# A change to a kernel

A Trainium2 kernel in raw Bass. Each change is traced through the code before it is run; then its result is given, and at the end why.

## The inputs

From the reference program:

~~~python
kernel_name = 'mk_gnn_resnorm_d4_gnn_r8_4f521a'
~~~

The reference program's inputs, by name, type and shape:

~~~text
x: float32 [12500, 64]
src: int32 [200000]
dst: int32 [200000]
edge_attr_16: float32 [200000, 16]
edge_attr_64: float32 [200000, 64]
L0_gnn_W_edge: float32 [16, 1]
L0_gnn_b_edge: float32 [1]
L0_gnn_W_node: float32 [64, 64]
L0_gnn_b_node: float32 [64]
L1_gnn_W_filter: float32 [64, 192]
L1_gnn_b_filter: float32 [64]
L1_gnn_gamma_filter: float32 [64]
L1_gnn_beta_filter: float32 [64]
L1_gnn_W_core: float32 [64, 192]
L1_gnn_b_core: float32 [64]
L1_gnn_gamma_core: float32 [64]
L1_gnn_beta_core: float32 [64]
L2_gnn_W: float32 [64, 64]
L2_gnn_a: float32 [128]
L3_gnn_W1: float32 [64, 64]
L3_gnn_b1: float32 [64]
L3_gnn_W2: float32 [64, 64]
L3_gnn_b2: float32 [64]
~~~

## The kernel

This version passes the check below. Parts that the changes do not touch are left out, as marked.

~~~python
from collections import namedtuple
from contextlib import ExitStack
import concourse.bass as bass
from concourse import mybir
ALU = mybir.AluOpType
ACT = mybir.ActivationFunctionType
AX = mybir.AxisListType
F32 = mybir.dt.float32
BF16 = mybir.dt.bfloat16
I32 = mybir.dt.int32
P = 128
N = 12500
E = 200000
D = 64
K16 = 16
W = -(-N // P)
NP = W * P
FULL_W = N // P
TAIL_N = N - FULL_W * P
T = -(-E // P)
FULL_T = E // P
HALF = E - FULL_T * P
TB = -(-T // P)
TAIL_T = FULL_T - (TB - 1) * P
G = 8
PAIR = 2 * G
S = -(-(T + W - 1) // P) * P
SB = S // P
ITER = S // PAIR
SPAD = S + 2 * PAIR
CH = S // 4
NOWHERE = 1 << 20
TRASH = NP
SROWS = NP + P
LANES = 4
WPC = 7
CHUNKS = W // WPC
D1 = D + 1
D2 = D + 2
ZEROS = 195
BIG = 2.0 ** 100
EPS = 1e-5
assert SB == TB and CHUNKS * WPC == W and CHUNKS % 2 == 0 and ITER % 2 == 0 and ITER * PAIR == S and CH <= 512 and SROWS * D1 // P % ZEROS == 0
def build(nc, x, src, dst, ea16, ea64, w_edge, b_edge, w_node, b_node,
          w_filter, b_filter, gamma_f, beta_f, w_core, b_core, gamma_c, beta_c,
          w_att, a_att, w1, b1, w2, b2, out):
    with ExitStack() as ctx:
        def sb(name, shape, dt=F32):
            return ctx.enter_context(nc.sbuf_tensor(name, shape, dt))
        def sem(name):
            return ctx.enter_context(nc.semaphore(name))
        def dram(name, shape, dt=F32):
            return nc.dram_tensor(name, shape, dt, kind="Internal").ap()
        lane_tab = [dram(f"lane_tab{k}", (SROWS, D1)) for k in range(LANES)]
        src_tab = dram("src_tab", (NP, 2 * D))
        att_tab = dram("att_tab", (NP, D2))
        gcn_tab = [dram(f"gcn_tab{k}", (NP, D)) for k in range(2)]
# ... lines 58 to 71 left out
        buf_b = sb("buf_b", [P, 2, G, 2 * D])
        buf_c = sb("buf_c", [P, 2, G, 2 * D])
        buf_d = sb("buf_d", [P, 2, G, 2 * D])
        rows = sb("rows", [P, 2, G, D2])
# ... lines 76 to 88 left out
        ident = sb("ident", [P, P])
# ... lines 90 to 92 left out
        ids = sb("ids", [P, TB])
# ... lines 94 to 127 left out
        xs = [aux_flat[:, xs_at + k * WPC * D:xs_at + (k + 1) * WPC * D].rearrange("p (w f) -> p w f", f=D) for k in range(2)]
        xt = [aux_flat[0:D, xt_at + k * WPC * P:xt_at + (k + 1) * WPC * P] for k in range(2)]
        ps = ctx.enter_context(nc.psum_tensor("ps", [P, 8, 512], F32))
        def region(k, n):
            return ps[:, k // 4, (k % 4) * P:(k % 4) * P + n]
        ps_flat = ps[:, :, :].rearrange("p a b -> p (a b)")
        def regions(bank, n):
            return ps[:, bank:bank + 2, :].rearrange("p c (k f) -> p (c k) f", f=P)[:, :, 0:n]
        def by_bank(ap):
            return ap.rearrange("p (k c) f -> p c k f", c=2)
# ... lines 138 to 142 left out
        t_row = aux[:, :, :].rearrange("p a b -> p (a b)")[:, TB * P:TB * P + S]
# ... lines 144 to 148 left out
        EB = P * K16
        sel = tab_flat[:, 0:TB * CH].rearrange("p (b s) -> p b s", s=CH)
        x_flat = tab_flat
        tab_d = tab_flat[:, 0:W * D].rearrange("p (w f) -> p w f", f=D)
        scratch = tab_flat[:, W * D:2 * W * D].rearrange("p (w f) -> p w f", f=D)
        stage = buf_a[:, :, :, :].rearrange("p a b c -> p (a b) c")
        NAMES = """pool_turn consts_made iotas_made tiles_clean tiles_loaded weights_loaded bias_loaded x_clean x_loaded
            ea_loaded0 ea_loaded1 ea_clean dve key_ready keyrow_made tcol_ready trow_made trow_copied sel_made sel_used steps_made gate_lin gate_done
            wt_made wt_copied wa_made fill_ready fill0 fill1 fill2 fill3
            node_in node_xs node_xt node_xtc node_out node_evac stage_full stage_free tab_stored
            l0_src l0_srow l0_og l0_s l0_idxf l0_b l0_bc l0_out l0_outc l0_sfree l0_done l0_dve lanes_done lane_in0 lane_in1 lane_in2 lane_in3 lane_again
            l1_idx l1_gfree l1_o l1_t l1_tc l1_ys l1_y l1_sq l1_yv l1_s1 l1_s2 l1_yfree l1_ybank e_turn e0 e1 e2 e3 ys0 ys1 l1_got0 l1_got1
            stat_done bn_ready bn_made bn_copied
            lb_y0 lb_y1 lb_y2 lb_y3 lb_z lb_zfree lb_o lb_min bn_rows lb_exp lb_dve lb_msg lb_made lb_out lb_accfree lb_acc
            ln_var ln_std
            l2_idx l2_got0 l2_got1 l2_nm l2_mask l2_max l2_maskfree l2_mx l2_hst0 l2_hst1 l2_hfree
            mx_done l2b_h0 l2b_h1 l2b_h2 l2b_h3 l2b_hfree l2b_o l2b_t l2b_tc l2b_s l2b_arg l2b_exp l2b_dve l2b_ow l2b_o32 l2b_out l2b_accfree l2b_acc
            elu_in elu_out gcn_in0 gcn_in1 gcn_st0 gcn_st1
# ... lines 167 to 175 left out
        def bc(ap, shape):
            return ap.to_broadcast(shape)
        def step_slice(t, g):
            return t[:, bass.ds(g * G, G)]
        def step_col(t, g, u):
            return t[:, bass.ds(g * G + u, 1)]
        def load8(engine, table, g, top):
            _, v = nc.values_load_multi_w_load_instructions(
                table[:, bass.ds(g * G, G)], engines=(engine,), min_val=0, max_val=top,
                skip_runtime_bounds_check_because="the table's entries are clamped to it")
            return v
        def load1(engine, table, g, top):
            _, v = nc.values_load_multi_w_load_instructions(
                table[:, bass.ds(g * G, 1)], engines=(engine,), min_val=0, max_val=top,
                skip_runtime_bounds_check_because="the table's entries are clamped to it")
            return v[0]
        def one_hot(engine, to, g):
            return engine.tensor_tensor(to, bc(iota[:, :].unsqueeze(1), [P, G, P]),
                                        bc(step_slice(dst_s, g).unsqueeze(2), [P, G, P]), ALU.is_equal)
        def window(t, w, n, start=0):
            return t[:, bass.ds(w, 1), start:start + n].rearrange("p a b -> p (a b)")
        block = ctx.enter_context(nc.Block())
        WN, WC, WF, WA = 0, D, 4 * D, 7 * D
        TN, TS, TE, TA, T1 = 0, D, 5 * D, 7 * D, 7 * D + D2
        a2 = sb("a2", [D, 2])
        w12 = sb("w12", [D, 2, D])
        @block.sync
        def _(sp):
            sp.wait_ge(s.tiles_clean, 2)
            body = (TB - 1) * P * P
            for tile, arr in ((src_t, src), (dst_t, dst)):
                sp.dma_start(tile[:, 0:TB - 1, :], arr[0:body].rearrange("(b t e) -> t b e", t=P, e=P)).then_inc(s.tiles_loaded, 16)
                sp.dma_start(tile[0:TAIL_T, TB - 1, :],
                             arr[body:FULL_T * P].rearrange("(t e) -> t e", e=P)).then_inc(s.tiles_loaded, 16)
                sp.dma_start(tile[TAIL_T:TAIL_T + 1, TB - 1, P - HALF:P],
                             arr[FULL_T * P:E].rearrange("(a e) -> a e", a=1)).then_inc(s.tiles_loaded, 16)
            sp.dma_start(we_bc[:, :], w_edge.rearrange("k a -> (a k)").partition_broadcast(P)).then_inc(s.weights_loaded, 16)
            sp.dma_start(be_c[:, :], b_edge.partition_broadcast(P)).then_inc(s.weights_loaded, 16)
            def load_ea(b, slot, done):
                view = x_flat[:, slot * EB:(slot + 1) * EB]
                if b < TB - 1:
                    sp.dma_start(view, ea16[b * P * P:(b + 1) * P * P, :].rearrange("(t e) k -> t (e k)", e=P)).then_inc(done, 16)
                else:
                    sp.dma_start(view[0:TAIL_T, :], ea16[b * P * P:FULL_T * P, :].rearrange("(t e) k -> t (e k)", e=P)).then_inc(done, 16)
                    sp.dma_start(view[TAIL_T:TAIL_T + 1, (P - HALF) * K16:EB],
                                 ea16[FULL_T * P:E, :].rearrange("(a e) k -> a (e k)", a=1)).then_inc(done, 16)
            for b in range(6):
                load_ea(b, b, s.ea_loaded0)
            sp.dma_start(wsm[0:D, WN:WN + D], w_node).then_inc(s.weights_loaded, 16)
            sp.dma_start(wsm[0:D, WC:WC + 3 * D], w_core).then_inc(s.weights_loaded, 16)
            sp.dma_start(wsm[0:D, WF:WF + 3 * D], w_filter).then_inc(s.weights_loaded, 16)
            sp.dma_start(wsm[0:D, WA:WA + D], w_att).then_inc(s.weights_loaded, 16)
            with nc.allow_non_contiguous_dma(reason="128 single elements, once"):
                sp.dma_start(a2[:, :], a_att.rearrange("(k d) -> d k", k=2)).then_inc(s.weights_loaded, 16)
            sp.dma_start(w12[:, 0, :], w1).then_inc(s.weights_loaded, 16)
            sp.dma_start(w12[:, 1, :], w2).then_inc(s.weights_loaded, 16)
            sp.dma_start(bias0[:, :], b_node.partition_broadcast(P)).then_inc(s.bias_loaded, 16)
            sp.dma_start(bias_d[:, 0:D], b_core.partition_broadcast(P)).then_inc(s.bias_loaded, 16)
            sp.dma_start(bias_d[:, D:2 * D], b_filter.partition_broadcast(P)).then_inc(s.bias_loaded, 16)
            sp.dma_start(bias3[:, 0, :], b1.partition_broadcast(P)).then_inc(s.bias_loaded, 16)
            sp.dma_start(bias3[:, 1, :], b2.partition_broadcast(P)).then_inc(s.bias_loaded, 16)
            for k, (gam, half) in enumerate(((gamma_c, 0), (gamma_f, 1), (beta_c, 0), (beta_f, 1))):
                sp.dma_start(bn_col[half * D:half * D + D, 2 + k // 2:3 + k // 2], gam.rearrange("(d a) -> d a", a=1)).then_inc(s.bias_loaded, 16)
            sp.wait_ge(s.x_clean, 1)
            sp.dma_start(x_n[:, 0:FULL_W, :], x[0:FULL_W * P, :].rearrange("(w p) f -> p w f", p=P)).then_inc(s.x_loaded, 16)
            sp.dma_start(x_n[0:TAIL_N, FULL_W, :], x[FULL_W * P:N, :]).then_inc(s.x_loaded, 16)
            for part, n in ((1, 6), (2, 1)):
                sp.wait_ge(s.ea_clean, part)
                for b in range(n):
                    load_ea(6 * part + b, b, s.ea_loaded1)
            sp.wait_ge(s.lanes_done, 1)
            def lane_rows(k):
                return lane_tab[k][0:NP, :].rearrange("(p w) f -> p w f", p=P)
            tab_l = tab_flat[:, 0:W * D1].rearrange("p (w f) -> p w f", f=D1)
            for k, to in ((0, acc[:, :, :]), (1, aux[:, :, :]), (2, tab_l)):
                sp.dma_start(to, lane_rows(k)).then_inc(lane_in[k], 16)
            sp.wait_ge(s.lane_again, 1)
            sp.dma_start(aux[:, :, :], lane_rows(3)).then_inc(lane_in[3], 16)
            def store_tab(table, n, base):
                with sp.Fori(0, CHUNKS // 2) as i:
                    for k in range(2):
                        c = i * 2 + k
                        sp.wait_ge(s.stage_full, c + (base + 1))
                        sp.dma_start(table.rearrange("(p w) f -> p w f", p=P)[:, bass.ds(c * WPC, WPC), :],
                                     stage[:, WPC * k:WPC * (k + 1), 0:n]).then_inc(s.tab_stored, 16)
                        sp.wait_ge(s.tab_stored, c * 16 + (base + 1) * 16)
                        sp.sem_inc(s.stage_free, 1)
            store_tab(src_tab, 2 * D, 0)
            y_out = [s.ys0, s.ys1]
            def load_edges(g, q):
                starts = load8(mybir.EngineType.SP, row_s, g, E - P)
                for u in range(G):
                    sp.dma_start(ea_s[:, q, u, :], ea64[bass.ds(starts[u], P), :]).then_inc(e_in[q], 16)
            def l1_pair(i, half, first):
                for b in range(2):
                    g = i * 2 + b
                    sp.wait_ge(s.l1_t, g + 1)
                    sp.sem_inc(s.e_turn, 1)
                    load_edges(g + 4, 2 * half + b)
                if not first:
                    for b in range(2):
                        sp.wait_ge(y_out[b], i * 16)
                        sp.sem_inc(s.l1_yfree, 1)
                for b in range(2):
                    g = i * 2 + b
                    sp.wait_ge(s.l1_y, g + 1)
                    sp.dma_start(y_stash[bass.ds(g, 1), :, :].rearrange("a p f -> (a p) f"),
                                 buf_c[:, b, :, :].rearrange("p u f -> p (u f)")).then_inc(y_out[b], 16)
# ... lines 284 to 295 left out
            with sp.Fori(0, ITER // 2) as i:
                for q in range(4):
                    g = i * 4 + q
                    sp.wait_ge(s.lb_zfree, g + 1)
                    sp.dma_start(y_buf[:, q, :, :].rearrange("p u f -> p (u f)"),
                                 y_stash[bass.ds(g, 1), :, :].rearrange("a p f -> (a p) f")).then_inc(y_in[q], 16)
            store_tab(att_tab, D2, CHUNKS)
            got, h_out = [s.l2_got0, s.l2_got1], [s.l2_hst0, s.l2_hst1]
            with sp.Fori(0, ITER) as i:
                for b in range(2):
                    sp.wait_ge(got[b], i * (G * 16) + G * 16)
                    sp.dma_start(h_stash[bass.ds(i * 2 + b, 1), :, :].rearrange("a p f -> (a p) f"),
                                 rows[:, b, :, :].rearrange("p u f -> p (u f)")).then_inc(h_out[b], 16)
                    sp.wait_ge(h_out[b], i * 16 + 16)
                    sp.sem_inc(s.e_turn, 1)
                    sp.wait_ge(s.l2_mask, i * 2 + b + 1)
                    sp.sem_inc(s.l2_hfree, 1)
            with sp.Fori(0, ITER // 2) as i:
                for q in range(4):
                    g = i * 4 + q
                    sp.wait_ge(s.l2b_hfree, g + 1)
                    sp.dma_start(l2b_h[q // 2][:, q % 2, :, :].rearrange("p u f -> p (u f)"),
                                 h_stash[bass.ds(g, 1), :, :].rearrange("a p f -> (a p) f")).then_inc(h_in[q], 16)
            for k, (ready, stored) in enumerate(((s.gcn_in0, s.gcn_st0), (s.gcn_in1, s.gcn_st1))):
                sp.wait_ge(ready, 1)
                sp.dma_start(gcn_tab[k].rearrange("(p w) f -> p w f", p=P), tab_d).then_inc(stored, 16)
            sp.wait_ge(s.result_ready, 1)
            sp.dma_start(out[0:FULL_W * P, :].rearrange("(w p) f -> p w f", p=P), x_n[:, 0:FULL_W, :]).then_inc(s.result_stored, 16)
# ... lines 324 to 326 left out
        def _(pool):
            pool.memset(zeros[:, :], 0.0).then_inc(s.fill_ready, 1)
            pool.memset(src_t, 0).then_inc(s.tiles_clean, 1)
            pool.memset(dst_t, NOWHERE).then_inc(s.tiles_clean, 1)
            pool.iota(step_i, [[1, S]], base=0, channel_multiplier=0).then_inc(s.iotas_made, 1)
            pool.iota(scr_i[:, 0:TB], [[P, TB]], base=0, channel_multiplier=1).then_inc(s.iotas_made, 1)
            pool.memset(x_n[:, FULL_W, :], 0.0).then_inc(s.x_clean, 1)
            pool.wait_ge(s.fill_ready, 1)
            runs = SROWS * D1 // P // ZEROS
            for k in range(LANES):
                pool.dma_start(lane_tab[k].rearrange("(p r) f -> p (r f)", p=P).rearrange("p (a z) -> p a z", z=ZEROS),
                               bc(zeros[:, :].unsqueeze(1), [P, runs, ZEROS])).then_inc(fill[k], 16)
            with pool.Fori(0, ITER) as i:
                for b in range(2):
                    g = i * 2 + b
                    pool.wait_ge(s.l0_outc, g + 3)
                    pool.sem_inc(s.pool_turn, 1)
                    for u in range(G):
                        k = u % LANES
                        pool.wait_ge(fill[k], i * 64 + (16 + 32 * b + 16 * (u // LANES)))
                        pool.sem_inc(s.l0_done if u == LANES - 1 else s.pool_turn, 1)
                        pool.indirect_dma_start(lane_tab[k][:, :], bass.IndirectOffsetOnAxis(ap=idx[:, b, u:u + 1], axis=0),
                                                rows[:, b, u, 0:D1], None, compute_op=ALU.add).then_inc(fill[k], 16)
            for k in range(LANES):
                pool.wait_ge(fill[k], 16 + 64 * ITER)
            pool.sem_inc(s.lanes_done, 1)
            def gathers(table, n, to, idx_ready, turn, free, got):
                with pool.Fori(0, ITER) as i:
                    for b in range(2):
                        pool.wait_ge(idx_ready, i * 2 + b + 1)
                        pool.sem_inc(turn, 1)
                        pool.wait_ge(free, i * 2 + b + 1)
                        pool.sem_inc(turn, 1)
                        for u in range(G):
                            pool.indirect_dma_start(to[:, b, u, 0:n], None, table[:, :],
                                                    bass.IndirectOffsetOnAxis(ap=idx[:, b, u:u + 1], axis=0)).then_inc(got[b], 16)
            pool.wait_ge(s.tab_stored, CHUNKS * 16)
            gathers(src_tab, 2 * D, buf_b, s.l1_idx, s.pool_turn, s.l1_gfree, [s.l1_got0, s.l1_got1])
            pool.wait_ge(s.bn_rows, 1)
            pool.sem_inc(s.lb_zfree, 4)
            with pool.Fori(0, ITER // 2) as i:
                for q in range(4):
                    g = i * 4 + q
                    z = z_buf[:, q, :, :]
                    pool.wait_ge(y_in[q], i * 16 + 16)
                    pool.sem_inc(s.pool_turn, 1)
                    pool.wait_ge(s.lb_made, g + 1)
                    pool.tensor_tensor(z, y_buf[:, q, :, :], bc(bn[:, 0:1, :], [P, G, 2 * D]), ALU.mult).then_inc(s.lb_z, 1)
                    pool.wait_ge(s.lb_z, g * 2 + 1)
                    pool.sem_inc(s.lb_zfree, 1)
                    pool.tensor_tensor(z, z, bc(bn[:, 1:2, :], [P, G, 2 * D]), ALU.add).then_inc(s.lb_z, 1)
            pool.wait_ge(s.tab_stored, 2 * CHUNKS * 16)
            gathers(att_tab, D2, rows, s.l2_idx, s.pool_turn, s.l2_hfree, [s.l2_got0, s.l2_got1])
            pool.wait_ge(s.gcn_st0, 16)
            gathers(gcn_tab[0], D, rows, s.g0_idx, s.pool_turn, s.g0_gfree, [s.g0_got0, s.g0_got1])
            pool.wait_ge(s.gcn_st1, 16)
            gathers(gcn_tab[1], D, rows, s.g1_idx, s.pool_turn, s.g1_gfree, [s.g1_got0, s.g1_got1])
        @block.scalar
        def _(act):
            act.wait_ge(s.weights_loaded, 16 * 9)
            act.wait_ge(s.gate_lin, 1)
            act.activation(gate_t, gate_t, ACT.Sigmoid, bias=be_c[:, 0:1]).then_inc(s.gate_done, 1)
            act.wait_ge(s.wt_made, 1)
            act.activation(wt[:, 0:7 * D], ps[:, 6, 0:7 * D], ACT.Copy).then_inc(s.wt_copied, 1)
            act.activation(wt[0:D, TA:TA + D], wsm[0:D, WA:WA + D], ACT.Copy).then_inc(s.wt_copied, 1)
            act.activation(xt[1][0:D, 0:D], ps[0:D, 7, 0:D], ACT.Copy).then_inc(s.wt_copied, 1)
            act.wait_ge(s.wa_made, 1)
            act.activation(wt[0:D, TA + D:TA + D2], ps[0:D, 7, D:D2], ACT.Copy).then_inc(s.wt_copied, 1)
            def node_copies(base, view):
                def x_copy(c, k):
                    act.activation(xs[k], view[:, bass.ds(c * WPC, WPC), :], ACT.Copy).then_inc(s.node_xs, 1)
                def xt_copy(c, k):
                    act.wait_ge(s.node_xt, c + (base + 1))
                    act.wait_ge(s.node_out, c + (base + 1))
                    act.activation(xt[k], ps[0:D, 2 * k:2 * k + 2, :].rearrange("p a b -> p (a b)")[:, 0:WPC * P],
                                   ACT.Copy).then_inc(s.node_xtc, 1)
# ... lines 403 to 412 left out
            def l0_gates_copy(g, b):
                act.wait_ge(s.l0_b, g + 1)
                act.activation(buf_d[:, b, :, :], regions(2 * b, P), ACT.Copy).then_inc(s.l0_bc, 1)
            def l0_rows_copy(g, b):
                act.wait_ge(s.l0_out, g + 1)
                act.wait_ge(s.l0_idxf, g + 1)
                act.wait_ge(s.l0_done, g + 1)
                act.activation(idx[:, b, :], idxf[:, b, :], ACT.Copy)
                act.activation(rows[:, b, :, 0:D1], regions(4 + 2 * b, D1), ACT.Copy).then_inc(s.l0_outc, 1)
            l0_gates_copy(0, 0)
            with act.Fori(0, ITER - 1) as i:
# ... lines 424 to 430 left out
            def std(n):
                act.wait_ge(s.ln_var, n)
                act.activation(col_b[:, :], col_a[:, :], ACT.Sqrt).then_inc(s.ln_std, 1)
            def indices(ready, got):
                for b in range(2):
                    act.activation(idx[:, b, :], src_s[:, b * G:b * G + G], ACT.Copy).then_inc(ready, 1)
            def next_indices(i, b, ready, got):
                act.wait_ge(got[b], i * (G * 16) + G * 16)
                act.activation(idx[:, b, :], src_s[:, bass.ds(i * PAIR + (PAIR + b * G), G)], ACT.Copy).then_inc(ready, 1)
            std(1)
            act.wait_ge(s.node_in, 3)
# ... lines 442 to 444 left out
            def l1_copies(g, b):
                act.wait_ge(s.l1_t, g + 1)
                act.activation(buf_d[:, b, :, :].rearrange("p u f -> p (u f)"), ps[:, b, :].bitcast(BF16), ACT.Copy)
                act.activation(buf_a[:, b, 0:4, :].rearrange("p u f -> p (u f)"), ps[:, 2 + b, :], ACT.Copy).then_inc(s.l1_tc, 1)
            for b in range(2):
                l1_copies(b, b)
            with act.Fori(0, ITER) as i:
                for b in range(2):
                    l1_copies(i * 2 + (b + 2), b)
                for b in range(2):
                    next_indices(i, b, s.l1_idx, got)
                    act.wait_ge(s.l1_yv, i * 2 + b + 1)
                    act.wait_ge(s.l1_s2, i * 2 + b + 1)
                    act.activation(sq[:, b, :, :], yv[:, b, :, :], ACT.Square).then_inc(s.l1_sq, 1)
            act.wait_ge(s.bn_ready, 1)
            act.activation(bn_col[:, 7:8], bn_col[:, 6:7], ACT.Sqrt).then_inc(s.bn_made, 1)
# ... lines 461 to 472 left out
            node_copies(2 * CHUNKS, x_n)
            act.wait_ge(s.l1_idx, 2 * ITER + 2)
            got = [s.l2_got0, s.l2_got1]
            indices(s.l2_idx, got)
# ... lines 477 to 479 left out
            def l2b_copies(i, half):
                for b in range(2):
                    act.wait_ge(s.l2b_t, i * 2 + (b + 1))
                    act.activation(ot_b[:, b, :, :].rearrange("p u f -> p (u f)"), ps[:, b, :].bitcast(BF16), ACT.Copy).then_inc(s.l2b_tc, 1)
            def l2b_hots(i, half, later):
                for b in range(2):
                    if later:
                        act.wait_ge(s.l2b_out, i * 2 + (b - 1))
                    act.activation(l2b_hot[half][:, b, :, :], ob4[:, 2 * half + b, :, :], ACT.Copy).then_inc(s.l2b_o32, 1)
            def l2b_turn(i, half, later):
                act.wait_ge(s.l2b_arg, i + 1)
                act.activation(ex[:, :, :], tmp_c[:, 2:4, :], ACT.Exp).then_inc(s.l2b_exp, 1)
                l2b_copies(i + 1, 1 - half)
                l2b_hots(i + 1, 1 - half, later)
# ... lines 494 to 505 left out
            std(4)
            act.wait_ge(s.l2_idx, 2 * ITER + 2)
            got = [s.g0_got0, s.g0_got1]
            indices(s.g0_idx, got)
# ... lines 510 to 513 left out
            node_copies(3 * CHUNKS, tab_d)
            act.wait_ge(s.g0_idx, 2 * ITER + 2)
            got = [s.g1_got0, s.g1_got1]
            indices(s.g1_idx, got)
# ... lines 518 to 524 left out
        def _(pe):
            pe.wait_ge(s.consts_made, 1)
            pe.wait_ge(s.key_ready, 1)
            for b in range(TB):
                last = pe.matmul(region(b, P), bc(key[:, b:b + 1], [P, P]), ident[:, :], start=True, stop=True)
            last.then_inc(s.keyrow_made, 1)
            pe.wait_ge(s.weights_loaded, 16 * 9)
            i64 = ident[0:D, 0:D]
            wps = ps[:, 6, :]
# ... lines 534 to 536 left out
            for at, frm in ((TN, WN), (TS, WC + D), (TS + D, WF + D), (TS + 2 * D, WC), (TS + 3 * D, WF),
                            (TE, WC + 2 * D), (TE + D, WF + 2 * D)):
                pe.matmul(wps[D:P, at:at + D], wsm[0:D, frm:frm + D], i64, start=True, stop=True)
            pe.matmul(ps[0:D, 7, 0:D], wsm[0:D, WA:WA + D], i64, start=True, stop=True).then_inc(s.wt_made, 1)
            pe.wait_ge(s.wt_copied, 3)
            pe.matmul(ps[0:D, 7, D:D2], xt[1][0:D, 0:D], a2[:, :], start=True, stop=True).then_inc(s.wa_made, 1)
            pe.wait_ge(s.wt_copied, 4)
            pe.wait_ge(s.tcol_ready, 1)
            for b in range(SB):
                last = pe.matmul(region(16 + b, P), bc(t_col[:, b:b + 1], [P, P]), ident[:, :], start=True, stop=True)
            last.then_inc(s.trow_made, 1)
            pe.wait_ge(s.trow_copied, 1)
            pe.wait_ge(s.gate_done, 1)
            with pe.Fori(0, 4) as c:
                pe.wait_ge(s.sel_made, c + 1)
                for k, t in enumerate((src_f, dst_f, gate_t)):
                    for b in range(TB):
                        last = pe.matmul(ps[:, k, 0:CH], t[:, b, :], sel[:, b, :], start=(b == 0), stop=(b == TB - 1))
                last.then_inc(s.sel_used, 1)
            pe.sem_inc(s.node_out, 2)
            def node_product(base, rhs, n, per_bank):
                def transposes(c, k):
                    pe.wait_ge(s.node_xs, c + (base + 1))
                    for w in range(WPC):
                        last = pe.matmul(region(8 * k + w, P)[0:D, :], xs[k][:, w, :], ident[:, :], start=True, stop=True)
                    last.then_inc(s.node_xt, 1)
                def products(c, k):
                    pe.wait_ge(s.node_xtc, c + (base + 1))
                    pe.wait_ge(s.node_evac, c + (base + (1 if per_bank == 4 else 2)))
                    bank = 4 + (2 * k if per_bank == 4 else 0)
                    for w in range(WPC):
                        at = (w % per_bank) * (512 // per_bank)
                        last = pe.matmul(ps[:, bank + w // per_bank, at:at + n], xt[k][:, w * P:w * P + P], rhs, start=True, stop=True)
                    last.then_inc(s.node_out, 1)
                transposes(0, 0)
                with pe.Fori(0, CHUNKS // 2 - 1) as i:
                    for k in range(2):
                        transposes(i * 2 + (k + 1), 1 - k)
                        products(i * 2 + k, k)
                transposes(CHUNKS - 1, 1)
                for k in range(2):
                    products(CHUNKS - 2 + k, k)
# ... lines 579 to 583 left out
            def l0_rows(g, b):
                pe.wait_ge(s.l0_src, g + 1)
                pe.wait_ge(s.l0_bc, g + 1)
                for u in range(G):
                    last = pe.matmul(region(8 * b + u, P), bc(srcg[:, b, u:u + 1], [P, P]), ident[:, :], start=True, stop=True)
                last.then_inc(s.l0_srow, 1)
            def l0_gates(g, b):
                pe.wait_ge(s.l0_og, g + 1)
                pe.wait_ge(s.l0_s, g + 1)
                for u in range(G):
                    last = pe.matmul(region(8 * b + u, P), buf_a[:, b, u, :], buf_b[:, b, u, :], start=True, stop=True)
                last.then_inc(s.l0_b, 1)
            def l0_sums(g, b):
                ws = load8(mybir.EngineType.PE, win_s, g, W - 1)
                pe.wait_ge(s.l0_bc, g + 3)
                pe.wait_ge(s.l0_outc, g + 1)
                for u in range(G):
                    o = 16 + 8 * b + u
                    pe.matmul(region(o, D1)[:, D:D1], buf_b[:, b, u, :], step_col(valid_s, g, u), start=True, stop=True)
                    last = pe.matmul(region(o, D), buf_d[:, b, u, :], window(tab, ws[u], D), start=True, stop=True)
                last.then_inc(s.l0_out, 1)
                pe.sem_inc(s.l0_sfree, 1)
            def l0_next(g, b):
                l0_rows(g, b)
                l0_sums(g - 1, 1 - b)
                l0_gates(g, b)
# ... lines 610 to 619 left out
            def l1_transposes(turn, q, g):
                b = q % 2
                pe.wait_ge(e_in[q], turn * (G * 16) + G * 16)
                pe.wait_ge(s.l1_o, g + 1)
                ob_ps = ps[:, b, :].bitcast(BF16)
                for u in range(G):
                    pe.transpose(ob_ps[:, u * P:u * P + P], ob[:, b, u, :], ident_b[:, :])
                for u in range(G // 2):
                    last = pe.transpose(ps[:, 2 + b, u * P:u * P + P],
                                        ea_s[:, q, 2 * u:2 * u + 2, :].rearrange("p a f -> p (a f)"), ident[:, :])
                last.then_inc(s.l1_t, 1)
            for b in range(2):
                l1_transposes(0, b, b)
            with pe.Fori(0, ITER // 2) as i:
                for half in range(2):
                    for b in range(2):
                        g = i * 4 + (2 * half + b)
                        ws = load8(mybir.EngineType.PE, win_s, g, W - 1)
                        pe.wait_ge(s.l1_tc, g + 1)
                        pe.wait_ge(s.l1_ybank, g + 1)
                        for u in range(G):
# ... lines 641 to 656 left out
            def add_group(left, right, g, b, bank, n):
                for c in range(2):
                    pe.matmul(ps[:, bank + c, :].rearrange("p (k f) -> p k f", f=P)[:, :, 0:n], zero_b[:, :],
                              bc(ident_b[:, 0:n].unsqueeze(1), [P, 4, n]), start=True, stop=False, skip_group_check=True)
                rel = load8(mybir.EngineType.PE, rel_s, g, (G - 1) * P)
                for u in range(G):
                    last = pe.matmul(ps_flat[:, bass.ds(rel[u] + bank * 512, n)], left[:, b, u, :], right[:, b, u, 0:n],
                                     start=False, stop=True, skip_group_check=True)
                return last
            def aggregate(left, right, n, left_ready, right_ready, free, done):
                with pe.Fori(0, ITER) as i:
                    for b in range(2):
                        g = i * 2 + b
                        pe.wait_ge(left_ready, g + 1)
                        pe.wait_ge(right_ready[b], i * (G * 16) + G * 16)
                        pe.wait_ge(free, g + 1)
                        add_group(left, right, g, b, 2 * b, n).then_inc(done, 1)
# ... lines 674 to 694 left out
            def l2b_transposes(g, q):
                pe.wait_ge(s.l2b_o, g + 1)
                for u in range(G):
                    last = pe.transpose(ps[:, q % 2, :].bitcast(BF16)[:, u * P:u * P + P], ob4[:, q, u, :], ident_b[:, :])
                last.then_inc(s.l2b_t, 1)
            def l2b_targets(g, b):
                ws = load8(mybir.EngineType.PE, win_s, g, W - 1)
                pe.wait_ge(s.l2b_tc, g + 1)
                for u in range(G):
                    last = pe.matmul(ps[:, 2, 6 * (b * G + u):6 * (b * G + u) + 6], ot_b[:, b, u, :], window(sums_b, ws[u], 6), start=True, stop=True)
                last.then_inc(s.l2b_s, 1)
            def l2b_sums(g, half, b):
                pe.wait_ge(s.l2b_o32, g + 1)
                pe.wait_ge(s.l2b_ow, g + 1)
                pe.wait_ge(s.l2b_accfree, g + 1)
                add_group(l2b_hot[half], l2b_rows[half], g, b, 4 + 2 * b, D1).then_inc(s.l2b_out, 1)
            def l2b_turn(i, half):
                for b in range(2):
                    l2b_transposes(i * 2 + (b + 2), 2 * (1 - half) + b)
                l2b_sums(i * 2, half, 0)
                for b in range(2):
                    l2b_targets(i * 2 + (b + 2), b)
                l2b_sums(i * 2 + 1, half, 1)
# ... lines 718 to 734 left out
        def _(dve):
            count = [0]
            def link(ins):
                count[0] += 1
                ins.then_inc(s.dve, 1)
                dve.wait_ge(s.dve, count[0])
            dve.wait_ge(s.iotas_made, 2)
            link(dve.tensor_copy(step_f, step_i))
            link(dve.tensor_copy(ids[:, :], scr_i[:, 0:TB]))
# ... lines 744 to 755 left out
            dve.sem_inc(s.consts_made, 1)
            dve.wait_ge(s.tiles_loaded, 96)
            link(dve.tensor_copy(src_f, src_t))
            link(dve.tensor_scalar(src_t, src_t, P.bit_length() - 1, None, ALU.arith_shift_right))
# ... lines 760 to 766 left out
            link(dve.tensor_copy(key[:, :], last_i[:, :]))
            dve.tensor_tensor(key[:, :], key[:, :], ids[:, :], ALU.add).then_inc(s.key_ready, 1)
            dve.wait_ge(s.keyrow_made, 1)
            key_row = ps[:, 0:4, :].rearrange("p a b -> p (a b)")[:, 0:TB * P]
            for c in range(SB):
                link(dve.tensor_scalar(junk, key_row, ids[:, c:c + 1], None, ALU.is_lt, ALU.add, accum_out=t_col[:, c:c + 1]))
            dve.sem_inc(s.tcol_ready, 1)
            dve.wait_ge(s.weights_loaded, 16 * 9)
            def gate_block(b, slot):
                v = x_flat[:, slot * EB:(slot + 1) * EB].rearrange("p (e k) -> p e k", k=K16)
                link(dve.tensor_tensor(v, v, bc(we_bc[:, :].unsqueeze(1), [P, P, K16]), ALU.mult))
                link(dve.tensor_reduce(gate_t[:, b, :], v, AX.X, ALU.add))
            dve.wait_ge(s.ea_loaded0, 16 * 6)
            for b in range(6):
                gate_block(b, b)
            dve.sem_inc(s.ea_clean, 1)
            dve.wait_ge(s.ea_loaded1, 16 * 6)
            for b in range(6):
                gate_block(6 + b, b)
            link(dve.memset(x_flat[:, 0:EB], 0.0))
            dve.sem_inc(s.ea_clean, 1)
            dve.wait_ge(s.ea_loaded1, 16 * 8)
            gate_block(12, 0)
            dve.sem_inc(s.gate_lin, 1)
            dve.wait_ge(s.trow_made, 1)
            trow_ps = ps[:, 4:8, :].rearrange("p a b -> p (a b)")[:, 0:S]
            link(dve.tensor_copy(t_row, trow_ps))
            link(dve.tensor_tensor(w_row, step_f, t_row, ALU.subtract))
            link(dve.tensor_scalar(win_s[:, 0:S], w_row[0:1, :], float(W - 1), None, ALU.min))
            link(dve.tensor_scalar(row_s[:, 0:S], t_row[32:33, :], float(P), float(E - P), ALU.mult, ALU.min))
            link(dve.tensor_scalar(junk, w_row, float(W - 1), float(P), ALU.min, ALU.mult))
            w_grp = junk.rearrange("p (a u) -> p a u", u=G)
            link(dve.tensor_tensor(rel_s[:, 0:S].rearrange("p (a u) -> p a u", u=G), w_grp[64:65],
                                   bc(w_grp[64:65, :, 0:1], [1, S // G, G]), ALU.subtract))
            dve.sem_inc(s.trow_copied, 1)
            dve.sem_inc(s.sel_used, 1)
            with dve.Fori(0, 4) as c:
                at = bass.ds(c * CH, CH)
                for b in range(TB):
                    last = dve.tensor_scalar(sel[:, b, :], t_row[:, at], ids[:, b:b + 1], None, ALU.is_equal)
                last.then_inc(s.sel_made, 1)
                dve.wait_ge(s.sel_used, c + 2)
                dve.tensor_copy(src_s[:, at], ps[:, 0, 0:CH])
                dve.scalar_tensor_tensor(dst_s[:, at], w_row[:, at], -float(P), ps[:, 1, 0:CH], ALU.mult, ALU.add)
                dve.tensor_copy(gate_s[:, at], ps[:, 2, 0:CH]).then_inc(s.steps_made, 1)
                dve.wait_ge(s.steps_made, c + 1)
            link(dve.tensor_scalar(valid_s[:, 0:S], dst_s[:, 0:S], 0.0, None, ALU.is_ge))
            link(dve.scalar_tensor_tensor(valid_s[:, 0:S], dst_s[:, 0:S], float(P), valid_s[:, 0:S], ALU.is_lt, ALU.mult))
            dve.wait_ge(s.bias_loaded, 16 * 9)
            dve.wait_ge(s.x_loaded, 32)
            dve.wait_ge(s.wt_copied, 4)
            dve.sem_inc(s.node_in, 1)
            def products(per_bank, k0, k1, k):
                n = 512 // per_bank
                b0 = 4 + (2 * k if per_bank == 4 else 0) + k0 // per_bank
                return ps[:, b0:b0 + 1, 0:(k1 - k0) * n].rearrange("p a (w f) -> p (a w) f", f=n)
            def chunks(base, evacuate):
                with dve.Fori(0, CHUNKS // 2) as i:
                    for k in range(2):
                        dve.wait_ge(s.node_out, i * 2 + (base + k + 3))
                        evacuate(i * 2 + k, k)
                dve.wait_ge(s.node_evac, base + CHUNKS + 2)
            def to_tab0(c, k):
                for k0, k1 in ((0, 4), (4, 7)):
                    last = dve.tensor_tensor(tab[:, bass.ds(c * WPC + k0, k1 - k0), 0:D], products(4, k0, k1, k)[:, :, 0:D],
                                             bc(bias0[:, :].unsqueeze(1), [P, k1 - k0, D]), ALU.add)
                last.then_inc(s.node_evac, 1)
# ... lines 834 to 839 left out
            with dve.Fori(0, ITER) as i:
                for b in range(2):
# ... lines 842 to 849 left out
                    dve.tensor_tensor(buf_b[:, b, :, :], regions(2 * b, P), bc(srcg[:, b, :].unsqueeze(2), [P, G, P]),
                                      ALU.is_equal).then_inc(s.l0_s, 1)
                    dve.wait_ge(s.l0_s, g + 1)
                    k = 0
                    def chain(ins):
                        nonlocal k
                        k += 1
                        ins.then_inc(s.l0_dve, 1)
                        dve.wait_ge(s.l0_dve, i * (2 * KL0) + (b * KL0 + k))
# ... lines 859 to 866 left out
            def norm(t, n):
                link(dve.tensor_reduce(col_a[:, :], t, AX.X, ALU.add))
                link(dve.tensor_scalar(col_a[:, :], col_a[:, :], 1.0 / D, None, ALU.mult))
                link(dve.tensor_tensor(t, t, bc(col_a[:, :].unsqueeze(2), [P, W, D]), ALU.subtract))
                link(dve.tensor_tensor(scratch, t, t, ALU.mult))
                link(dve.tensor_reduce(col_a[:, :], scratch, AX.X, ALU.add))
                dve.tensor_scalar(col_a[:, :], col_a[:, :], 1.0 / D, EPS, ALU.mult, ALU.add).then_inc(s.ln_var, 1)
                dve.wait_ge(s.ln_std, n)
                link(dve.reciprocal(col_b[:, :], col_b[:, :]))
                link(dve.tensor_tensor(x_n[:, :, :], t, bc(col_b[:, :].unsqueeze(2), [P, W, D]), ALU.mult))
# ... lines 877 to 894 left out
            def to_src_tab(c, k):
                dve.wait_ge(s.stage_free, c + 1)
                for k0 in range(0, WPC, 2):
                    k1 = min(k0 + 2, WPC)
                    pr = products(2, k0, k1, k)
                    last_stage = dve.tensor_copy(stage[:, WPC * k + k0:WPC * k + k1, :], pr[:, :, 0:2 * D])
                    last = dve.tensor_tensor(tab[:, bass.ds(c * WPC + k0, k1 - k0), :], pr[:, :, 2 * D:4 * D],
                                             bc(bias_d[:, :].unsqueeze(1), [P, k1 - k0, 2 * D]), ALU.add)
                last_stage.then_inc(s.stage_full, 1)
                last.then_inc(s.node_evac, 1)
# ... lines 905 to 958 left out
            def add_windows(g, bank, w0, n, order):
                a = acc_w[:, bass.ds(w0, G), 0:n]
                dve.wait_ge(order, g + 1)
                return dve.tensor_tensor(a, a, regions(bank, n), ALU.add).then_inc(order, 1)
# ... lines 963 to 969 left out
            def lb_add(g, q):
                w0 = load1(mybir.EngineType.DVE, win_s, g, W - 1)
                dve.wait_ge(s.lb_out, g + 1)
                add_windows(g, 2 * q, w0, D1, s.lb_acc)
                dve.wait_ge(s.lb_acc, g + 2)
                dve.sem_inc(s.lb_accfree, 1)
# ... lines 976 to 1011 left out
            def to_att_tab(c, k):
                dve.wait_ge(s.stage_free, c + (CHUNKS + 1))
                for k0, k1 in ((0, 4), (4, 7)):
                    pr = products(4, k0, k1, k)
                    to = stage[:, WPC * k + k0:WPC * k + k1, :]
                    dve.tensor_copy(to[:, :, 0:D], pr[:, :, 0:D])
                    last_stage = dve.tensor_copy(to[:, :, D1:D2], pr[:, :, D:D1])
                    last = dve.tensor_copy(sums[:, bass.ds(c * WPC + k0, k1 - k0), 0:1], pr[:, :, D1:D2])
                last_stage.then_inc(s.stage_full, 1)
                last.then_inc(s.node_evac, 1)
# ... lines 1022 to 1062 left out
                def chain(ins):
                    nonlocal k
                    k += 1
                    ins.then_inc(s.l2b_dve, 1)
                    dve.wait_ge(s.l2b_dve, i * KL2 + k)
# ... lines 1068 to 1080 left out
            def l2b_add(g, b):
                w0 = load1(mybir.EngineType.DVE, win_s, g, W - 1)
                dve.wait_ge(s.l2b_out, g + 3)
                add_windows(g, 4 + 2 * b, w0, D1, s.l2b_acc)
                dve.wait_ge(s.l2b_acc, g + 2)
                dve.sem_inc(s.l2b_accfree, 1)
# ... lines 1087 to 1129 left out
            def to_acc(c, k, conv):
                for k0, k1 in ((0, 4), (4, 7)):
                    last = dve.tensor_tensor(acc[:, bass.ds(c * WPC + k0, k1 - k0), 0:D], products(4, k0, k1, k)[:, :, 0:D],
                                             bc(bias3[:, conv:conv + 1, :], [P, k1 - k0, D]), ALU.add)
                last.then_inc(s.node_evac, 1)
# ... lines 1135 to 1167 left out
_INS = ['x', 'src', 'dst', 'edge_attr_16', 'edge_attr_64', 'L0_gnn_W_edge', 'L0_gnn_b_edge', 'L0_gnn_W_node', 'L0_gnn_b_node',
# ... lines 1169 to 1171 left out
def kernel(**inputs):
# ... lines 1173 to 1178 left out
    for name in _INS:
        a = _np.ascontiguousarray(inputs[name])
        arrays[f"in_{name}_dram"] = a
        args.append(nc.dram_tensor(f"in_{name}_dram", a.shape, _mybir.dt.from_np(a.dtype), kind="ExternalInput").ap())
    out = nc.dram_tensor("out_dram", (N, D), _mybir.dt.float32, kind="ExternalOutput").ap()
# ... lines 1184 to 1187 left out
~~~

## The check

Each version is built for the chip and then run in the instruction-level simulator with its race detector on. The run must end, and the outputs must be finite and agree with the reference within bounds. A version can fail by a data race, a semaphore race, a deadlock, NaN or inf, wrong values, a read of memory that it has not written, or a refusal by the build. The simulator fills memory that was never written with NaN and refuses most reads of bytes that still belong to an earlier tile.

## Change 1, to the kernel above

~~~diff
--- before.py
+++ after.py
@@ -28,7 +28,8 @@
 SB = S // P
 ITER = S // PAIR
 SPAD = S + 2 * PAIR
-CH = S // 4
+CHUNKS_S = 4
+CH = S // CHUNKS_S
 NOWHERE = 1 << 20
 TRASH = NP
 SROWS = NP + P
@@ -194,6 +195,9 @@
                                         bc(step_slice(dst_s, g).unsqueeze(2), [P, G, P]), ALU.is_equal)
         def window(t, w, n, start=0):
             return t[:, bass.ds(w, 1), start:start + n].rearrange("p a b -> p (a b)")
+        def blocks_of(c):
+            first, last = max(c * CH - (W - 1), 0), c * CH + CH - 1
+            return range(first // P, last // P + 1)
         block = ctx.enter_context(nc.Block())
         WN, WC, WF, WA = 0, D, 4 * D, 7 * D
         TN, TS, TE, TA, T1 = 0, D, 5 * D, 7 * D, 7 * D + D2
@@ -239,10 +243,12 @@
             sp.wait_ge(s.x_clean, 1)
             sp.dma_start(x_n[:, 0:FULL_W, :], x[0:FULL_W * P, :].rearrange("(w p) f -> p w f", p=P)).then_inc(s.x_loaded, 16)
             sp.dma_start(x_n[0:TAIL_N, FULL_W, :], x[FULL_W * P:N, :]).then_inc(s.x_loaded, 16)
-            for part, n in ((1, 6), (2, 1)):
-                sp.wait_ge(s.ea_clean, part)
-                for b in range(n):
-                    load_ea(6 * part + b, b, s.ea_loaded1)
+            for half in range(2):
+                sp.wait_ge(s.ea_clean, half + 1)
+                for b in range(3):
+                    load_ea(6 + 3 * half + b, 3 * half + b, s.ea_loaded1)
+            sp.wait_ge(s.ea_clean, 3)
+            load_ea(12, 0, s.ea_loaded1)
             sp.wait_ge(s.lanes_done, 1)
             def lane_rows(k):
                 return lane_tab[k][0:NP, :].rearrange("(p w) f -> p w f", p=P)
@@ -547,18 +553,19 @@
             last.then_inc(s.trow_made, 1)
             pe.wait_ge(s.trow_copied, 1)
             pe.wait_ge(s.gate_done, 1)
-            with pe.Fori(0, 4) as c:
+            for c in range(CHUNKS_S):
+                blocks = blocks_of(c)
                 pe.wait_ge(s.sel_made, c + 1)
                 for k, t in enumerate((src_f, dst_f, gate_t)):
-                    for b in range(TB):
-                        last = pe.matmul(ps[:, k, 0:CH], t[:, b, :], sel[:, b, :], start=(b == 0), stop=(b == TB - 1))
+                    for n, b in enumerate(blocks):
+                        last = pe.matmul(ps[:, k, 0:CH], t[:, b, :], sel[:, n, :], start=(n == 0), stop=(n == len(blocks) - 1))
                 last.then_inc(s.sel_used, 1)
             pe.sem_inc(s.node_out, 2)
             def node_product(base, rhs, n, per_bank):
                 def transposes(c, k):
                     pe.wait_ge(s.node_xs, c + (base + 1))
                     for w in range(WPC):
-                        last = pe.matmul(region(8 * k + w, P)[0:D, :], xs[k][:, w, :], ident[:, :], start=True, stop=True)
+                        last = pe.transpose(region(8 * k + w, P)[0:D, :], xs[k][:, w, :], ident[:, :])
                     last.then_inc(s.node_xt, 1)
                 def products(c, k):
                     pe.wait_ge(s.node_xtc, c + (base + 1))
@@ -779,12 +786,16 @@
             dve.wait_ge(s.ea_loaded0, 16 * 6)
             for b in range(6):
                 gate_block(b, b)
-            dve.sem_inc(s.ea_clean, 1)
-            dve.wait_ge(s.ea_loaded1, 16 * 6)
-            for b in range(6):
+                if b % 3 == 2:
+                    dve.sem_inc(s.ea_clean, 1)
+            dve.wait_ge(s.ea_loaded1, 16 * 3)
+            for b in range(3):
                 gate_block(6 + b, b)
             link(dve.memset(x_flat[:, 0:EB], 0.0))
             dve.sem_inc(s.ea_clean, 1)
+            dve.wait_ge(s.ea_loaded1, 16 * 6)
+            for b in range(3, 6):
+                gate_block(6 + b, b)
             dve.wait_ge(s.ea_loaded1, 16 * 8)
             gate_block(12, 0)
             dve.sem_inc(s.gate_lin, 1)
@@ -800,10 +811,10 @@
                                    bc(w_grp[64:65, :, 0:1], [1, S // G, G]), ALU.subtract))
             dve.sem_inc(s.trow_copied, 1)
             dve.sem_inc(s.sel_used, 1)
-            with dve.Fori(0, 4) as c:
-                at = bass.ds(c * CH, CH)
-                for b in range(TB):
-                    last = dve.tensor_scalar(sel[:, b, :], t_row[:, at], ids[:, b:b + 1], None, ALU.is_equal)
+            for c in range(CHUNKS_S):
+                at = slice(c * CH, (c + 1) * CH)
+                for n, b in enumerate(blocks_of(c)):
+                    last = dve.tensor_scalar(sel[:, n, :], t_row[:, at], ids[:, b:b + 1], None, ALU.is_equal)
                 last.then_inc(s.sel_made, 1)
                 dve.wait_ge(s.sel_used, c + 2)
                 dve.tensor_copy(src_s[:, at], ps[:, 0, 0:CH])
~~~

### Trace

1. The diff, hunk by hunk.
 - Constants: `CHUNKS_S = 4`, and `CH = S // CHUNKS_S` has the same value.
 - `blocks_of(c)`: new helper that gives a range of tile blocks.
 - SP: attribute loads 6..11 become two batches of three (`x_flat` slots 0-2, then 3-5), gated by `ea_clean` 1 and 2. Load 12 goes to slot 0 after `ea_clean` 3. All increment `ea_loaded1`.
 - PE: selection loop unrolled over c, fewer blocks, `sel[:, n, :]`, PSUM banks 0-2.
 - PE: `node_product` transposes use `pe.transpose` with `ident`.
 - DVE: `ea_clean` rises after blocks 2 and 5. The waits on `ea_loaded1` are now 48, 96 and 128, with the memset of slot 0 in between.
 - DVE: selection loop unrolled, `sel[:, n, :]`, `at` a static slice.

2. Sizes. T = ceil(200000/128) = 1563, FULL_T = 1562, HALF = 64, TB = 13, W = 98, S = ceil(1660/128)*128 = 1664, SB = 13, CH = 416. EB = 2048, so six slots cover 12288 columns of `x_flat`, as before.

3. Does `blocks_of` omit a block that some step needs? `t_col` counts keys below a step: `t_row[s]` = #(key < s), where a key is a tile's last window plus its id. With windows 0..97, t lies in [s-97, s] while real tiles remain.
 - c=0: steps 0..415, first 0, last 415, blocks 0..3.
 - c=1: 416-97 = 319 and 831, blocks 2..6.
 - c=2: 735 and 1247, blocks 5..9.
 - c=3: 1151 and 1663, blocks 8..12.
 At s = 1663 every full tile's key (at most 1561+97 = 1658) is below s, so t is at least 1562, which lies in block 12. Each block left out would contribute only zeros. The lines forming `last_i` are left out, but the bound only needs last window at most 97 for full tiles. The range is sufficient.

4. Do `sel` slots agree between engines? DVE writes `sel[:, n, :]` using `ids[:, b:b + 1]`, and PE multiplies `t[:, b, :]` by `sel[:, n, :]`, both enumerating `blocks_of(c)`. At most five slots are used out of thirteen. Each slot read was written in that same trip. `start=(n == 0)` and `stop=(n == len(blocks) - 1)` bracket one group per bank 0, 1, 2, so no two open groups share a bank.

5. Is `sel`, or a PSUM bank, reused too early? DVE does `sem_inc(s.sel_used, 1)` first, so `wait_ge(s.sel_used, c + 2)` is 2 at c=0 and 5 at c=3, each satisfied by PE's increment on its last matmul. PE's c=1 matmuls wait `sel_made` 2, which DVE raises only after `wait_ge(s.steps_made, 1)`, attached to the last copy out of PSUM. VectorE is a FIFO by the Trainium skill's PSUM page, and the copies were in that order before. The handshake holds on the first, middle and last trips.

6. Is the `pe.transpose` legal? Input `xs[k][:, w, :]` is [128, 64], output `region(...)[0:D, :]` is [64, 128] in the fp32 `ps`, and identity is [128, 128]. `xs` comes from `aux_flat`, whose declaration is left out; the same `ident` already serves `pe.transpose` on `ea_s` into `ps`. The value equals xs.T @ ident, and `last.then_inc(s.node_xt, 1)` remains. No fault is visible here.

7. Are the `x_flat` slots freed before being refilled? DVE's `gate_block` uses `link`, which waits for each instruction, so `ea_clean` = 1 after b=2 means slots 0-2 have been read, and 2 after b=5 means slots 3-5 have. SP loads 6,7,8 after 1 and 9,10,11 after 2. The memset of slot 0 follows `gate_block(6, 0)` and is linked; `ea_clean` 3 then releases load 12. Reuse is ordered by these lines, provided each gate reads data that has landed.

8. Does `dve.wait_ge(s.ea_loaded1, 16 * 3)` mean that loads 6, 7 and 8 landed? SP does not wait for them:
 `sp.wait_ge(s.ea_clean, half + 1)` then `load_ea(6 + 3 * half + b, 3 * half + b, s.ea_loaded1)`.
 The second batch is gated only by `ea_clean` 2, which DVE raises after `gate_block(5, 5)`, work on the old loads of `ea_loaded0`. DVE waits for none of loads 6..8 between `ea_clean` 1 and 2. A run: `ea_clean`=1, SP issues 6,7,8; DVE computes blocks 3,4,5; `ea_clean`=2, SP issues 9,10,11; up to six DMAs, 96 counts, are now in flight on one semaphore. DVE waits for 48.

9. Does anything order 6..8 before 9..11? Both batches come from the SP queue. The Trainium skill's DMA page says completion is not FIFO per issuing engine, and that when DMAs in flight share one semaphore a wait can pass on the later one's early engine completions; it asks for one semaphore per in-flight slot. For instance 6 and 7 give 32, and load 9, or a mixture of partial counts from 8, 9 and 10, gives the other 16. Then `gate_block(6 + 2, 2)` reads and multiplies slot 2 while load 8 may still be writing it. No line closes this.

10. Was it so before? Previously all six loads were issued against a wait of 96, the entire count in flight, and load 12 was issued only after `ea_clean` 2, raised after that wait. Every wait equalled all outstanding increments. The change breaks that property.

11. The next wait, 96, has the same flaw: `ea_clean` 3 releases load 12, whose two DMAs add 32, before DVE reaches `wait_ge(s.ea_loaded1, 16 * 6)`. Eight DMAs may be counting towards 96, so slots 3..5 might be read unlanded. The last wait, 128, is the full total and is sound.

12. No deadlock appears: `ea_clean` reaches 3 without needing load 12, and the counts 48, 96 and 128 are all reachable. Weighing up: the selection change and the transposes hold. The fault is in the shared `ea_loaded1`: the wait for 48 can be met by increments of different, mutually unordered DMAs. The data race on slots 0..2 is its consequence, ranked behind it because the ambiguous wait is the origin and comes first. The forecast is a report of a semaphore race at that wait.

Verdict before the run: it fails with a semaphore race (chance of passing: 5 in 100).

### Result

The version failed with a semaphore race.

~~~text
SemaphoreRace: DVE (I-5978) waits for semaphore $110 ea_loaded1 >= 48, which can be met by SP (I-87) (incremented it to 16), SP (I-88) (incremented it to 32), SP (I-89) (incremented it to 48) and also by SP (I-91) (incremented it to 64), SP (I-92) (incremented it to 80), SP (I-93) (incremented it to 96): on hardware the wait may pass after either.
~~~

## Trying a fix

Steps 8 and 9 found it: the DVE wait `ea_loaded1 >= 48` (I-5978) can be met by SP I-87 to I-89, loads 6 to 8, and also by I-91 to I-93, loads 9 to 11. Concurrent batches need separate semaphores; step 11's wait for 96 needs mending too.

~~~diff
--- before.py
+++ after.py
@@ -247,7 +247,7 @@
                 sp.wait_ge(s.ea_clean, half + 1)
                 for b in range(3):
-                    load_ea(6 + 3 * half + b, 3 * half + b, s.ea_loaded1)
+                    load_ea(6 + 3 * half + b, 3 * half + b, (s.ea_loaded0, s.ea_loaded1)[half])
             sp.wait_ge(s.ea_clean, 3)
-            load_ea(12, 0, s.ea_loaded1)
+            load_ea(12, 0, s.ea_loaded0)
             sp.wait_ge(s.lanes_done, 1)
             def lane_rows(k):
@@ -789,13 +789,13 @@
                 if b % 3 == 2:
                     dve.sem_inc(s.ea_clean, 1)
-            dve.wait_ge(s.ea_loaded1, 16 * 3)
+            dve.wait_ge(s.ea_loaded0, 16 * 9)
             for b in range(3):
                 gate_block(6 + b, b)
             link(dve.memset(x_flat[:, 0:EB], 0.0))
             dve.sem_inc(s.ea_clean, 1)
-            dve.wait_ge(s.ea_loaded1, 16 * 6)
+            dve.wait_ge(s.ea_loaded1, 16 * 3)
             for b in range(3, 6):
                 gate_block(6 + b, b)
-            dve.wait_ge(s.ea_loaded1, 16 * 8)
+            dve.wait_ge(s.ea_loaded0, 16 * 11)
             gate_block(12, 0)
             dve.sem_inc(s.gate_lin, 1)
~~~

Loads 6 to 8 raise `ea_loaded0` from 96 to 144 only after its wait for 96, through `ea_clean` 1. Load 12 raises it to 176 only after the wait for 144, through `ea_clean` 3. Loads 9 to 11 alone raise `ea_loaded1`, to 48. Every wait therefore counts all increments not ordered after it. No semaphore is added. Left-out waits on either name, or a hidden fault in the new transposes, are the remaining risks. Chance of passing: 90 in 100.

The patched version passed the check.

The run confirms that splitting the counts over `ea_loaded0` and `ea_loaded1` cures the race; the patched version was not run on a chip. All three batches keep their `ea_clean` gates, so no overlap is given up. "Concurrent batches need separate semaphores" is too strong: one semaphore serves where the wait takes the whole count in flight, as before the change. Issuing the second batch only after the first wait has passed would also do for the wait for 48. The change of the wait for 96 was not tested alone. No further place to mend shows in the printed lines.

## Why change 1 failed

The rule for DMAs that share one semaphore is that an increment which a wait for a count does not need is safe only when it is ordered after the wait or after the increments that the wait counted. Before the change, the wait for 96 took everything in flight, and `ea_clean` 2, which releases load 12, came after it.

A chip could be harmed too: by the Trainium skill's DMA page, a shared semaphore can pass on a later DMA's early completions, so `gate_block(8, 2)` could read slot 2 before load 8 lands. That outcome was not run.

The trace in hindsight. The forecast was right. Steps 8 and 9 decided it: SP's second batch depends only on work over old loads, and nothing orders its completions after the first batch's. Recounting T = 1563, S = 1664, the block ranges 0..3, 2..6, 5..9 and 8..12, and the counts 48, 96 and 128 agrees with the code. Step 11 named a second mixed wait, 96, which load 12 could help to meet; the message stops at the first, so it was not seen to fail. The patched version lacks it: it waits for 48 on `ea_loaded1`, and load 12 counts on `ea_loaded0`. Steps 3 and 6 rested partly on left-out lines, for `last_i` and `aux_flat`; the patched version keeps the block ranges and the transposes unchanged, and it passed with them.

To carry over. When a change splits one batch of DMAs into several on one semaphore, check for each partial wait whether the next batch can be issued before that wait has passed and before the first batch has landed. If it can, count the next batch on another semaphore, or issue it only after that wait or after the first batch's full count has arrived.
